# A change to a kernel

A Trainium2 kernel in raw Bass. Each change is traced through the code before it is run; then its result is given, and at the end why.

## The inputs

The reference program's inputs, by name, type and shape:

~~~text
L0_attn_x: float32 [16, 256, 128]
L0_attn_W_qkv: float32 [384, 128]
L0_attn_W_o: float32 [128, 128]
L0_ffn_ln1_g: float32 [128]
L0_ffn_ln1_b: float32 [128]
L0_ffn_ln2_g: float32 [128]
L0_ffn_ln2_b: float32 [128]
L0_ffn_wq: float32 [128, 128]
L0_ffn_bq: float32 [128]
L0_ffn_wk: float32 [128, 128]
L0_ffn_bk: float32 [128]
L0_ffn_wv: float32 [128, 128]
L0_ffn_bv: float32 [128]
L0_ffn_wo: float32 [128, 128]
L0_ffn_bo: float32 [128]
L0_ffn_gate_w: float32 [128, 8]
L0_ffn_gate_b: float32 [8]
L0_ffn_w1: float32 [8, 128, 512]
L0_ffn_b1: float32 [8, 512]
L0_ffn_w2: float32 [8, 512, 128]
L0_ffn_b2: float32 [8, 128]
L1_attn_Wqkv: float32 [384, 128]
L1_attn_bqkv: float32 [384]
L1_attn_Wout: float32 [128, 128]
L1_attn_bout: float32 [128]
L1_ffn_gate_W: float32 [8, 128]
L1_ffn_w1_e: float32 [8, 128, 512]
L1_ffn_w3_e: float32 [8, 128, 512]
L1_ffn_w2_e: float32 [8, 512, 128]
L1_ffn_w1_s: float32 [8, 128, 64]
L1_ffn_w3_s: float32 [8, 128, 64]
L1_ffn_w2_s: float32 [8, 64, 128]
~~~

## The kernel

This version passes the check below. Parts that the changes do not touch are left out, as marked.

~~~python
from contextlib import ExitStack
import concourse.bass as bass
from concourse import mybir
F32 = mybir.dt.float32
BF16 = mybir.dt.bfloat16
I32 = mybir.dt.int32
U16 = mybir.dt.uint16
ALU = mybir.AluOpType
ACT = mybir.ActivationFunctionType
AX = mybir.AxisListType.X
P = 128
SEQS, SEQ, D = 16, 256, 128
TILES = SEQS * SEQ // P
HEADS, HD = 16, 8
PAIRS = HEADS // 2
SCALE = HD ** -0.5
EPS = 1e-5
EXPERTS, FF = 8, 512
CHUNKS = FF // P
GROUPS = 4
REGION = SEQS * SEQ + P
SPARE = EXPERTS * REGION
SHARED = SPARE + EXPERTS * P
SLOTS = SHARED + SEQS * SEQ
W0 = 2 * FF
W1 = 3 * FF
B0 = FF + D
PART_ROWS = 6 * HD
# ... lines 29 to 31 left out
SHARED_BLOCKS = (0, TILES)
BLOCKS = tuple(SHARED_BLOCKS[n] + (n + 1) * TILES + EXPERTS - 1 for n in range(2))
# ... lines 34 to 38 left out
BLOCKNO = MULT128 + 32
# ... lines 40 to 42 left out
    def __init__(self, sem, per, passed=None):
        self.sem, self.per, self.passed = sem, per, passed
    def after(self, b, k=None):
        return b * self.per + (self.per if k is None else k)
def begun(b):
    return not isinstance(b, int) or b >= 0
def stand_apart(eng, count, b):
    if not isinstance(b, int):
        eng.sem_inc(count.passed, 1)
# ... lines 52 to 59 left out
        self.at = [0, self.queries[0][1]]
# ... lines 61 to 67 left out
def allocate(nc, ctx, t):
    c = Chip()
    def sb(name, shape, dt):
        return ctx.enter_context(nc.sbuf_tensor(name, shape, dt))
# ... lines 72 to 77 left out
    c.bc = sb("bc", [P, CONSTS], F32)
# ... lines 79 to 82 left out
    c.idf = sb("idf", [P, P], F32)
# ... lines 84 to 89 left out
    c.table = sb("table", [P, 2, TILES + 72], I32)
    c.padrow = sb("padrow", [P, EXPERTS], I32)
    c.zero = sb("zero", [P, D], F32)
    c.b0 = sb("b0", [P, EXPERTS * B0], BF16)
    c.three = sb("three", [P, P], BF16)
    c.ps = ctx.enter_context(nc.psum_tensor("ps", [P, 8, 512], F32))
    c.rows = nc.dram_tensor("rows", (SLOTS, D), F32).ap()
# ... lines 97 to 104 left out
def load_phase(nc, c, t):
    with ExitStack() as ctx:
        def sb(name, shape, dt):
            return ctx.enter_context(nc.sbuf_tensor(name, shape, dt))
# ... lines 109 to 121 left out
        def _(sp):
# ... lines 123 to 126 left out
            for e in range(EXPERTS):
                sp.dma_start(c.rows[SPARE + e * P:SPARE + (e + 1) * P, :], c.zero[:, :]).then_inc(loaded, 16)
# ... lines 129 to 163 left out
def run_pipeline(eng, body, last, lead=4):
# ... lines 165 to 176 left out
    def step(self, ins):
        self.k += 1
        assert self.k <= self.per, (self.sem, self.k)
        ins.then_inc(self.sem, 1)
# ... lines 181 to 184 left out
class Phase:
# ... lines 186 to 196 left out
    def sb(self, name, shape, dt=F32):
        return self.ctx.enter_context(self.nc.sbuf_tensor(f"{name}_{self.n}", shape, dt))
    def count(self, name, per):
        return Count(self.semaphore(name), per, self.passed)
    def chain(self, name, per):
        return Chain(self.semaphore(name), per, self.passed)
def spread(ap, n, at):
    return ap.unsqueeze(at).broadcast_to([*ap.shape[:at], n, *ap.shape[at:]])
class Front:
# ... lines 206 to 225 left out
    def gather(self, nc, pool, b, r):
# ... lines 227 to 234 left out
        nc.gpsimd.tensor_copy(self.idx[:, r, :, :], c.posn[:, bass.ds(b * 2, 2), :]).then_inc(self.idx_copied.sem, 1)
# ... lines 236 to 287 left out
        def step(ins):
            ch.step(ins)
            pool.wait_ge(ch.sem, ch.so_far(b))
            stand_apart(pool, ch, b)
# ... lines 292 to 318 left out
    def add_bo(self, nc, pool, b):
# ... lines 320 to 324 left out
        nc.gpsimd.tensor_tensor(a, a, spread(self.c.bc[:, BO:BO + D], 2, 1), ALU.add).then_inc(self.a_bo.sem, 1)
class Route:
    def __init__(self, ph, c, layer):
        self.c, self.layer, self.k = c, layer, layer + 1
        E = EXPERTS
        self.rows = ph.sb("rows", [P, DEEP, 2, D])
# ... lines 331 to 390 left out
    def transpose(self, nc, pe, b, r, bank):
        pe.wait_ge(self.rows_ready.sem, self.rows_ready.after(b))
        for t in range(2):
            ins = nc.tensor.transpose(bank[:, t * P:(t + 1) * P], self.rows[:, r, t, :], self.c.idf[:, :])
        ins.then_inc(self.hT_done.sem, 1)
# ... lines 396 to 411 left out
    def choices(self, nc, dve, b, bank):
        if not live(b):
            return
        c, ch, E = self.c, self.choose, EXPERTS
# ... lines 416 to 418 left out
        def step(ins):
            ch.step(ins)
            dve.wait_ge(ch.sem, ch.so_far(b))
# ... lines 422 to 435 left out
        if self.layer:
            step(nc.vector.scalar_tensor_tensor(self.place[:, :, :], self.best[:, :, :], -BIG, self.l[:, :, :],
                                                ALU.mult, ALU.add))
            first_of(self.place, self.mx2, self.next)
            step(nc.vector.tensor_tensor(self.both[:, :, :], self.best[:, :, :], self.next[:, :, :], ALU.add))
            step(nc.vector.tensor_tensor(self.ex[:, :, 0:E], self.l[:, :, :], over(self.mx[:, :]), ALU.subtract))
        ch.end()
    def gate_exp(self, nc, act, b):
        if not self.layer or not live(b):
# ... lines 445 to 448 left out
        E, c, m = EXPERTS, self.c, self.both
# ... lines 450 to 456 left out
    def take_slots(self, nc, dve, b, bank):
        if not live(b):
            return
        c, ch, E = self.c, self.slots, EXPERTS
        dve.wait_ge(self.counted.sem, self.counted.after(b))
        ch.begin()
        def step(ins):
            ch.step(ins)
            dve.wait_ge(ch.sem, ch.so_far(b))
        step(nc.vector.tensor_tensor(self.place[:, :, :], bank[:, 0:2 * E].rearrange("p (t e) -> p t e", t=2),
                                     spread(c.run[:, :], 2, 1), ALU.add))
        step(nc.vector.tensor_tensor(c.run[:, :], bank[:, 2 * E:3 * E], c.run[:, :], ALU.add))
        for k, chosen in enumerate((self.best, self.next)[:self.k]):
            step(nc.vector.tensor_tensor(self.u[:, :, :], self.place[:, :, :], chosen[:, :, :], ALU.mult))
            step(nc.vector.reduce_sum(self.slot[:, :, k], self.u[:, :, :], AX))
        if self.layer:
# ... lines 473 to 475 left out
            gates = c.gates[:, bass.ds(b * 2, 2), :]
            nc.vector.tensor_scalar(gates[:, :, 0], self.tie[:, :], 0.25, None, ALU.mult)
            step(nc.vector.tensor_tensor(self.u[:, :, :], self.ex[:, :, 0:E], self.next[:, :, :], ALU.mult))
            step(nc.vector.reduce_sum(self.mx2[:, :], self.u[:, :, :], AX))
            nc.vector.scalar_tensor_tensor(gates[:, :, 1], self.mx2[:, :], 0.25, self.tie[:, :], ALU.mult, ALU.mult)
        for k, chosen in enumerate((self.best, self.next)[:self.k]):
            nc.vector.tensor_copy(c.chosen[:, k, bass.ds(b * 2, 2), :], chosen[:, :, :])
        step(nc.vector.tensor_copy(c.slots[:, bass.ds(b * 2, 2), 0:self.k], self.slot[:, :, 0:self.k]))
        ch.end()
    def scatter(self, nc, pool, b, r):
# ... lines 486 to 490 left out
        if begun(b - 1):
            pool.wait_ge(self.scattered.sem, self.scattered.after(b - 1))
            stand_apart(pool, self.scattered, b - 1)
        nc.gpsimd.tensor_copy(self.idx[:, :, :], c.slots[:, bass.ds(b * 2, 2), :]).then_inc(self.idx_copied.sem, 1)
        pool.wait_ge(self.idx_copied.sem, self.idx_copied.after(b))
        stand_apart(pool, self.idx_copied, b)
        for k in range(self.k):
            for t in range(2):
                nc.gpsimd.indirect_dma_start(
                    out=c.rows[:, :], out_offset=bass.IndirectOffsetOnAxis(ap=self.idx[:, t, k:k + 1], axis=0),
                    in_=self.rows[:, r, t, :], in_offset=None).then_inc(self.scattered.sem, 16)
    def scatter_shared(self, nc, sp, b, r):
# ... lines 503 to 505 left out
        if begun(b - 1):
            sp.wait_ge(self.shared_out.sem, self.shared_out.after(b - 1))
        dst = self.c.rows[bass.ds(b * (2 * P) + SHARED, 2 * P), :].rearrange("(t p) d -> p t d", t=2)
        sp.dma_start(dst, self.rows[:, r, :, :]).then_inc(self.shared_out.sem, 16)
def attention_phase(nc, c, t, n, kind, terms, layer):
    with ExitStack() as ctx:
        ph = Phase(nc, ctx, n)
        which = {"full": 0, "causal": 1, "band": 2}[kind.name]
        biased = not kind.causal
        f = Front(ph, c, terms, kind.full, biased)
        rt = Route(ph, c, layer) if layer is not None else None
# ... lines 517 to 527 left out
        o = ph.sb("o", [P, 2, D])
        onT = ph.sb("onT", [P, 2 * P])
        a1 = ph.sb("a1", [P, 2, D])
        second_ps = [c.ps[:, 2 * s:2 * s + 2, :] for s in range(2)]
        first_ps = [c.ps[:, 4 + s, :] for s in range(2)]
        pv_ps, misc = c.ps[:, 6, :], c.ps[:, 7, :]
# ... lines 534 to 555 left out
        def _(sp):
# ... lines 557 to 563 left out
            def body(i, r):
# ... lines 565 to 571 left out
                if live(b):
                    sp.wait_ge(split.sem, split.after(b))
                    if begun(b - DEEP):
# ... lines 575 to 579 left out
                    if begun(b - DEEP):
                        sp.wait_ge(second_done.sem, second_done.after(b - DEEP))
                    for par in range(2):
                        row = PART_ROWS * par
                        for count in (3, 2, 1):
                            src = c.parts[rb, 0, 0:count, par]
                            sp.dma_start(c.q[row:row + HD * count, rb, :, :].rearrange("p u q -> p (u q)"),
                                         src).then_inc(operands_in.sem, 16)
                            src = c.parts[rb, 1, 3 - count:4 - count, par].broadcast_to([count, HD, PAIRS * SEQ])
                            sp.dma_start(c.k[row:row + HD * count, rb, par, :, :].rearrange("p u q -> p (u q)"),
                                         src).then_inc(operands_in.sem, 16)
                            row += HD * count
                if rt and rt.layer:
                    rt.scatter_shared(nc, sp, i - 5, (r - 5) % DEEP)
            run_pipeline(sp, body, SEQS + 4, LEAD)
            sp.wait_ge(operands_in.sem, operands_in.after(SEQS - 1))
            sp.wait_ge(max_in.sem, max_in.after(SEQS - 1))
            if rt and rt.layer:
                sp.wait_ge(rt.shared_out.sem, rt.shared_out.after(SEQS - 1))
        @block.gpsimd
        def _(pool):
            def body(i, r):
                f.gather(nc, pool, i, r)
                if live(i - 1):
# ... lines 604 to 606 left out
                    split.step(nc.gpsimd.tensor_tensor(rest[:, 0, :, :], qk[:, :, :], part[:, 0, :, :], ALU.subtract))
                    split.step(nc.gpsimd.tensor_tensor(part[:, 1, :, :], qk[:, :, :], part[:, 0, :, :], ALU.subtract))
                    pool.wait_ge(split.sem, split.so_far(i - 1))
                    stand_apart(pool, split, i - 1)
                    split.step(nc.gpsimd.tensor_tensor(part[:, 2, :, :], rest[:, 0, :, :], part[:, 1, :, :],
                                                       ALU.subtract))
# ... lines 613 to 619 left out
            run_pipeline(pool, body, SEQS + 4, LEAD)
# ... lines 621 to 623 left out
        def _(act):
            def body(i, r):
                for u in range(8):
                    b, unit = (i - 4, u + 5) if u < 3 else (i - 3, u - 3)
                    if live(b):
                        act.wait_ge(second_done.sem, second_done.after(b, unit + 1))
                        if not isinstance(b, int) or 4 * b + unit // 2 > 1:
# ... lines 631 to 633 left out
                    if u in (0, 4) and live(i - 4):
                        half = u // 4
                        if begun(i - 4):
                            act.wait_ge(pv_done.sem, pv_done.after(i - 4, 2 * half + 2))
                        if begun(i - 5):
# ... lines 639 to 642 left out
                    if u == 0 and live(i - 1):
                        act.wait_ge(qk_done.sem, qk_done.after(i - 1))
                        if begun(i - 2):
# ... lines 646 to 658 left out
                    if u == 1 and live(i - 3):
                        act.wait_ge(mT_done.sem, mT_done.after(i - 3))
                        if begun(i - 4):
# ... lines 662 to 671 left out
                    if u == 6 and live(i - 4):
                        if begun(i - 4):
# ... lines 674 to 683 left out
            run_pipeline(act, body, SEQS + 4, LEAD)
        @block.vector
        def _(dve):
            def tile(b, k):
                if kind.full:
                    return a1[:, k, :]
                return c.X[:, bass.ds(b * 2 + k, 1), :].rearrange("p a d -> p (a d)")
            def divide_tile(b, rb, qt):
# ... lines 692 to 696 left out
                if kind.band:
                    dve.wait_ge(em_done.sem, em_done.after(b))
                    e = em[:, rb, qt, :, :].rearrange("p r (j h) -> p j h r", j=4)
                    for h in range(2):
                        ins = nc.vector.scalar_tensor_tensor(den[:, :, 2 * h:2 * h + 2], e[:, :, h, :],
                                                             c.bc[:, NPAD + qt:NPAD + qt + 1],
                                                             denom[:, :, 2 * h:2 * h + 2], ALU.mult, ALU.add)
# ... lines 704 to 708 left out
                divide.step(nc.vector.tensor_tensor(o[:, qt, :].rearrange("p (j g e) -> p j g e", j=4, g=GROUPS),
                                                    turned[:, :, :, 0:HD], spread(rden[:, :, :], HD, 3), ALU.mult))
                if qt == 1:
                    divide.end()
            def body(i, r):
                for s in range(16):
                    if s == 0:
                        if live(i - 3):
                            b = i - 3
                            dve.wait_ge(first_max.sem, first_max.after(b))
                            if kind.band and begun(b - 1):
                                dve.wait_ge(em_done.sem, em_done.after(b - 1))
                            max_steps.begin()
                            if kind.band:
                                for qt in range(2):
                                    ins = nc.vector.tensor_scalar(m[:, qt, :, :], m[:, qt, :, :],
                                                                  c.bc[:, FLOOR + qt:FLOOR + qt + 1], None, ALU.max)
# ... lines 726 to 733 left out
                    if s == 9 and live(i - 1):
                        dve.wait_ge(v_done.sem, v_done.after(i - 1))
                        if begun(i - 1 - DEEP):
                            dve.wait_ge(pv_done.sem, pv_done.after(i - 1 - DEEP))
                        bv = {"full": BV0, "causal": BVZ, "band": BV1}[kind.name]
                        bias = c.bc[:, bv:bv + D].rearrange("p (h e) -> p h e", h=HEADS)
                        for k in range(2):
                            ins = nc.vector.tensor_tensor(
                                c.v[:, (r - 1) % DEEP, k, :, 0:HD],
                                misc[:, k * D:(k + 1) * D].rearrange("p (h e) -> p h e", h=HEADS), bias, ALU.add)
# ... lines 744 to 750 left out
                    if s == 14 and live(i - 4):
                        b = i - 4
                        dve.wait_ge(out_done.sem, out_done.after(b))
                        y = misc[:, 0:2 * D].rearrange("p (k d) -> p k d", k=2)
                        x = c.X[:, bass.ds(b * 2, 2), :]
                        add_steps.begin()
                        if kind.full:
                            dve.wait_ge(f.a_bo.sem, f.a_bo.after(b))
                            add_steps.step(nc.vector.tensor_tensor(a1[:, :, :], y, c.A[:, bass.ds(b * 2, 2), :], ALU.add))
                            dve.wait_ge(add_steps.sem, add_steps.so_far(b))
                            add_steps.step(nc.vector.scalar_tensor_tensor(x, a1[:, :, :], 0.5, x, ALU.mult, ALU.add))
                        else:
                            add_steps.step(nc.vector.tensor_tensor(x, y, x, ALU.add))
                            if kind.band:
                                dve.wait_ge(add_steps.sem, add_steps.so_far(b))
                                add_steps.step(nc.vector.tensor_tensor(x, x, spread(c.bc[:, BOUT:BOUT + D], 2, 1),
                                                                       ALU.add))
# ... lines 768 to 775 left out
                    if live(b):
# ... lines 777 to 779 left out
                        if s == 0:
                            if begun(b - 1):
# ... lines 782 to 785 left out
            run_pipeline(dve, body, SEQS + 4, LEAD)
        @block.tensor
        def _(pe):
            def score(out, lhsT, rhs, mask):
                nc_ins = nc.tensor.matmul(out, lhsT, rhs, start=True, stop=mask is None)
                if mask is not None:
                    at, cols_ = mask
                    nc_ins = nc.tensor.matmul(out[:, at[0]:at[1]], c.idb[:, :], cols_, start=False, stop=True)
                return nc_ins
            def first(b, rb, s):
# ... lines 796 to 799 left out
                if not isinstance(b, int) or 16 * b + s > 1:
# ... lines 801 to 811 left out
            def second(b, rb, u):
                if u == 0:
                    pe.wait_ge(max_in.sem, max_in.after(b))
                if not isinstance(b, int) or 8 * b + u > 1:
                    pe.wait_ge(exp_done.sem, exp_done.after(b, u - 1))
                for h in range(2):
                    for kt in range(2):
# ... lines 819 to 824 left out
                        at = kind.at[kt]
                        ins = score(second_ps[u % 2][:, h, at:at + count],
# ... lines 827 to 829 left out
            def values(b, rb, j):
                pe.wait_ge(exp_done.sem, exp_done.after(b, 2 * j + 2))
                if j == 0:
                    pe.wait_ge(v_taken.sem, v_taken.after(b))
                    if begun(b - 1):
# ... lines 835 to 837 left out
                for kt, lo, count, opens in kind.sums:
                    for g in range(GROUPS):
                        at = kind.at[kt] + lo - kind.queries[kt][0]
                        to = (j % 2) * SEQ + lo
                        ins = nc.tensor.matmul(pv_ps[32 * g:32 * g + 32, to:to + count],
                                               c.v[:, rb, kt, 4 * j + g, :],
                                               prob[:, (2 * j + g // 2) % 4, g % 2, at:at + count],
                                               start=opens, stop=not opens or kt == 1)
                ins.then_inc(pv_done.sem, 1)
            def body(i, r):
                for s in range(16):
# ... lines 849 to 859 left out
                    if s == 0 and live(i - 1):
                        pe.wait_ge(nT_taken.sem, nT_taken.after(i - 1))
                        for w in range(2):
                            ins = nc.tensor.matmul(misc[:, w * SEQ:(w + 1) * SEQ], c.wqkv[:, which, w * D:(w + 1) * D],
# ... lines 864 to 885 left out
                    if s == 8 and live(i - 1):
# ... lines 887 to 892 left out
                        for k in range(2):
                            ins = nc.tensor.matmul(misc[:, k * D:(k + 1) * D], nT[:, k * P:(k + 1) * P],
                                                   c.wqkv[:, which, 2 * D:3 * D], start=True, stop=True)
                        ins.then_inc(v_done.sem, 1)
                    if s in (9, 11) and live(i - 4):
                        qt = (s - 9) // 2
                        if begun(i - 4):
# ... lines 900 to 910 left out
                        for j in range(4):
                            ins = nc.tensor.transpose(misc[:, j * P:(j + 1) * P], oT[:, j, qt * P:(qt + 1) * P],
                                                      c.idf[:, :])
                        ins.then_inc(o_turned.sem, 1)
                    if s == 12 and live(i - 4):
                        pe.wait_ge(divide.sem, divide.after(i - 4))
                        for k in range(2):
                            ins = nc.tensor.transpose(misc[:, k * P:(k + 1) * P], o[:, k, :], c.idf[:, :])
                        ins.then_inc(onT_done.sem, 1)
                    if s == 13 and live(i - 4):
                        pe.wait_ge(onT_taken.sem, onT_taken.after(i - 4))
                        for k in range(2):
                            ins = nc.tensor.matmul(misc[:, k * D:(k + 1) * D], onT[:, k * P:(k + 1) * P],
                                                   c.wo[:, which, :], start=True, stop=True)
                        ins.then_inc(out_done.sem, 1)
                    if s == 15 and live(i):
# ... lines 927 to 931 left out
                        for k in range(2):
                            ins = nc.tensor.transpose(misc[:, k * P:(k + 1) * P], f.n[:, k, :], c.idf[:, :])
                        ins.then_inc(nT_done.sem, 1)
            run_pipeline(pe, body, SEQS + 4, LEAD)
def route_phase(nc, c, t, n):
    with ExitStack() as ctx:
        ph = Phase(nc, ctx, n)
        f = Front(ph, c, 1, False, False)
        rt = Route(ph, c, 1)
        hT_ps, logit_ps, count_ps = c.ps[:, 0, :], c.ps[:, 1, :], c.ps[:, 2, :]
        block = ctx.enter_context(nc.Block())
        @block.sync
        def _(sp):
            sp.dma_start(c.w[:, :], t["w1"]).then_inc(c.weights, 16)
            def body(i, r):
                rt.scatter_shared(nc, sp, i - 2, (r - 2) % DEEP)
            run_pipeline(sp, body, SEQS + 1, LEAD)
            sp.wait_ge(rt.shared_out.sem, rt.shared_out.after(SEQS - 1))
        @block.gpsimd
        def _(pool):
            def body(i, r):
# ... lines 953 to 955 left out
            run_pipeline(pool, body, SEQS + 2, LEAD)
            pool.wait_ge(rt.scattered.sem, rt.scattered.after(SEQS - 1))
        @block.vector
        def _(dve):
            def body(i, r):
# ... lines 961 to 963 left out
                if live(b):
                    dve.wait_ge(f.rs_steps.sem, f.rs_steps.after(b))
                    if begun(b - DEEP):
                        dve.wait_ge(rt.scattered.sem, rt.scattered.after(b - DEEP))
                        dve.wait_ge(rt.shared_out.sem, rt.shared_out.after(b - DEEP))
                    for k in range(2):
                        x = c.X[:, bass.ds(b * 2 + k, 1), :].rearrange("p a d -> p (a d)")
                        ins = nc.vector.tensor_scalar(rt.rows[:, rb, k, :], x, f.mv[:, k, 0:1], f.rs[:, 1, k:k + 1],
                                                      ALU.subtract, ALU.mult)
                    ins.then_inc(rt.rows_ready.sem, 1)
                f.combine(nc, dve, i, r)
            run_pipeline(dve, body, SEQS + 2, LEAD)
        @block.scalar
        def _(act):
            def body(i, r):
                rt.gate_exp(nc, act, i - 3)
                rt.take_hT(nc, act, i - 2, hT_ps)
            run_pipeline(act, body, SEQS + 2, LEAD)
        @block.tensor
        def _(pe):
            def body(i, r):
                if live(i - 3):
                    rt.counts(nc, pe, i - 3, count_ps)
                if live(i - 2):
                    rt.transpose(nc, pe, i - 2, (r - 2) % DEEP, hT_ps)
                    rt.logits(nc, pe, i - 2, logit_ps)
            run_pipeline(pe, body, SEQS + 2, LEAD)
def moe_phase(nc, c, t, n, layer):
    E = EXPERTS
    shared, blocks = SHARED_BLOCKS[layer], BLOCKS[layer]
    stride = W1 if layer else W0
    ups = layer + 1
    with ExitStack() as ctx:
        ph = Phase(nc, ctx, n)
        cnt = ph.sb("cnt", [P, E])
# ... lines 999 to 1026 stand in the diff
        def alive(b):
# ... lines 1028 to 1036 stand in the diff
            for k in range(lead + 4 * turns, blocks + 1):
                body(0, k)
        def moved(counts, turn, k):
            return counts[k % 4].sem, counts[k % 4].after(turn + k // 4)
        def table_entry(eng, which, b, top):
            return eng.value_load(c.table[0:1, which, bass.ds(b, 1)], min_val=0, max_val=top)
        @block.vector
        def _(dve):
            table.begin()
            def step(ins):
                table.step(ins)
# ... lines 1048 to 1054 stand in the diff
                                         ALU.is_gt))
            step(nc.vector.reduce_sum(nblk[:, :], over[:, :, :], AX))
# ... lines 1057 to 1075 stand in the diff
            step(nc.vector.tensor_tensor(shifts[:, :], shifts[:, :], bc(REGB, E), ALU.subtract))
            for k in range(layer + 1):
                step(nc.vector.tensor_tensor(pick[:, :, :], c.chosen[:, k, :, :], spread(shifts[:, :], TILES, 1),
                                             ALU.mult))
                step(nc.vector.reduce_sum(shift[:, :], pick[:, :, :], AX))
                nc.vector.tensor_tensor(c.posn[:, :, k], c.slots[:, :, k], shift[:, :], ALU.add)
            nc.vector.tensor_copy(c.run[:, :], bc(REGB, E))
# ... lines 1083 to 1097 stand in the diff
                                            ALU.mult).then_inc(hid_done.sem, 1)
            pipeline(dve, body)
        @block.scalar
        def _(act):
            def body(turn, k):
                i = turn * 4 + k
                if alive(i + 1):
                    act.wait_ge(up_done.sem, up_done.after(i + 1))
                    if layer:
# ... lines 1107 to 1113 stand in the diff
                    act.wait_ge(x_turned.sem, x_turned.after(i + 2))
                    if layer:
                        ins = nc.scalar.activation(xT[:, k % 2, :], xT_ps[:, 0:P], ACT.Copy)
                    else:
                        ins = nc.scalar.activation(xT[:, k % 2, :], xT_ps[:, 0:P], ACT.Identity,
                                                   bias=c.col[:, B2:B2 + 1], scale=c.col[:, G2:G2 + 1])
                    ins.then_inc(x_taken.sem, 1)
# ... lines 1121 to 1134 stand in the diff
                i = turn * 4 + k
                if alive(i + 5):
                    sp.wait_ge(x_turned.sem, x_turned.after(i + 1))
                    load(turn, k + 5)
                if alive(i - 1):
# ... lines 1140 to 1153 stand in the diff
                    c.table[0:1, 1, bass.ds(turn * 4 + first, count)], engines=[mybir.EngineType.PE],
                    min_val=0, max_val=E - 1 + layer, skip_runtime_bounds_check_because="the table holds experts only")
                for k in range(count):
                    expert[first + k] = values[k]
            def body(turn, k):
                i = turn * 4 + k
# ... lines 1160 to 1205 stand in the diff
        f = Front(ph, c, 3, False, False)
        stored = ph.count("stored", 16)
        block = ctx.enter_context(nc.Block())
        @block.gpsimd
        def _(pool):
            for b in range(SEQS):
                if b:
                    pool.wait_ge(f.y_landed.sem, f.y_landed.after(b - 1))
                f.gather(nc, pool, b, b % DEEP)
        @block.vector
        def _(dve):
            for b in range(SEQS):
                f.combine(nc, dve, b, b % DEEP)
        @block.sync
        def _(sp):
            for b in range(SEQS):
                sp.wait_ge(f.stat_steps.sem, f.stat_steps.after(b, 3))
                sp.dma_start(t["out"].rearrange("(n p) d -> p n d", p=P)[:, 2 * b:2 * b + 2, :],
                             c.X[:, 2 * b:2 * b + 2, :]).then_inc(stored.sem, 16)
            if begun(SEQS - 1):
                sp.wait_ge(stored.sem, stored.after(SEQS - 1))
def macaron(nc, t, stop=99):
    with ExitStack() as ctx:
        c = allocate(nc, ctx, t)
        load_phase(nc, c, t)
        phases = [lambda n: attention_phase(nc, c, t, n, Kind("full"), 0, 0),
                  lambda n: moe_phase(nc, c, t, n, 0),
                  lambda n: attention_phase(nc, c, t, n, Kind("causal"), 1, None),
                  lambda n: attention_phase(nc, c, t, n, Kind("full"), 0, 0),
                  lambda n: moe_phase(nc, c, t, n, 0),
                  lambda n: route_phase(nc, c, t, n),
# ... lines 1237 to 1242 left out
def lay_out(inputs):
# ... lines 1244 to 1248 left out
    def over_partitions(*rows):
        return np.ascontiguousarray(np.broadcast_to(np.concatenate(rows)[None, :], (P, sum(len(r) for r in rows))))
    turn = np.arange(D).reshape(PAIRS, 2, HD).transpose(1, 2, 0).reshape(D)
    def qkv(wq, wk, wv):
        return np.concatenate([wq[:, turn], wk[:, turn], wv], axis=1)
    l0, l1 = i["L0_attn_W_qkv"].T, i["L1_attn_Wqkv"].T
    wqkv = np.stack([qkv(i["L0_ffn_wq"], i["L0_ffn_wk"], i["L0_ffn_wv"]),
                     qkv(l0[:, 0:D], l0[:, D:2 * D], l0[:, 2 * D:]),
                     qkv(l1[:, 0:D], l1[:, D:2 * D], l1[:, 2 * D:])], axis=1)
    wo = np.stack([i["L0_ffn_wo"], i["L0_attn_W_o"].T, i["L1_attn_Wout"].T], axis=1)
    gw = np.stack([i["L0_ffn_gate_w"], i["L1_ffn_gate_W"].T], axis=1)
    def down(w):
        return w.reshape(-1, CHUNKS, P, D).transpose(2, 0, 1, 3).reshape(P, -1, FF)
    w0 = np.concatenate([i["L0_ffn_w1"].transpose(1, 0, 2), down(i["L0_ffn_w2"])], axis=2).reshape(P, -1)
    up = [np.concatenate([i[f"L1_ffn_{w}_e"].transpose(1, 0, 2), i[f"L1_ffn_{w}_s"].transpose(1, 0, 2).reshape(P, 1, FF)],
                         axis=1) for w in ("w1", "w3")]
    w1 = np.concatenate([*up, np.concatenate([down(i["L1_ffn_w2_e"]), down(i["L1_ffn_w2_s"].reshape(1, FF, D))],
# ... lines 1266 to 1275 left out
    bc = np.concatenate([over_partitions(
        i["L0_ffn_bo"], i["L0_ffn_bv"], np.zeros(D, f32), b1[2 * D:], i["L1_attn_bout"],
        i["L0_ffn_gate_b"], np.arange(8, 0, -1).astype(f32), tri8.ravel(), (np.arange(8) * REGION).astype(f32)),
        floor, pads, over_partitions((np.arange(TILES) * P).astype(f32), np.arange(72).astype(f32))], axis=1)
    col = np.stack([i["L0_ffn_ln1_g"], i["L0_ffn_ln1_b"], i["L0_ffn_bq"][turn], i["L0_ffn_bk"][turn],
                    i["L0_ffn_ln2_g"], i["L0_ffn_ln2_b"], b1[0:D][turn], b1[D:2 * D][turn]], axis=1)
# ... lines 1282 to 1307 left out
    out = {
        "x": i["L0_attn_x"].reshape(-1, D), "bc": bc, "col": col, "wqkv": wqkv, "wo": wo, "gw": gw, "w0": w0, "w1": w1,
        "b0": np.concatenate([i["L0_ffn_b1"], i["L0_ffn_b2"]], axis=1), "idf": ident, "idb": half(ident),
# ... lines 1311 to 1313 left out
def kernel(**inputs):
# ... lines 1315 to 1320 left out
    t["out"] = nc.dram_tensor("out_x", (SEQS * SEQ, D), F32, kind="ExternalOutput").ap()
    macaron(nc, t)
    r = _run(nc, [{f"in_{k}": v for k, v in arrays.items()}], core_ids=[0])
    return r.results[0]["out_x"].reshape(SEQS, SEQ, D)
~~~

## The check

Each version is built for the chip and then run in the instruction-level simulator with its race detector on. The run must end, and the outputs must be finite and agree with the reference within bounds. A version can fail by a data race, a semaphore race, a deadlock, NaN or inf, wrong values, a read of memory that it has not written, or a refusal by the build. The simulator fills memory that was never written with NaN and refuses most reads of bytes that still belong to an earlier tile. The race detector takes semaphore waits and drains, with what follows from them, as order. Queue order serves between TensorE's matmuls and transposes, except in the row-tile case below; on another engine it does not order a compute instruction's write after an earlier compute instruction's read, whatever the distance. It also counts as data races, when nothing orders them, two engines on one PSUM bank and 32-partition quadrant, reads included; two matmuls from different row tiles of one tiling mode into one bank and quadrant; and two Pool instructions in which different Q7 cores both read or both write the same 16 partitions, the cores being counted from each operand's start partition. A wait on an engine's compute instruction covers its earlier compute instructions. Most reads of SBUF or PSUM bytes last written under another tensor's name are refused, padding included.

## Change 1, to the kernel above

~~~diff
--- before.py
+++ after.py
@@ -999,28 +999,26 @@
         over = ph.sb("over", [P, E, TILES])
         nblk, ends = ph.sb("nblk", [P, E]), ph.sb("ends", [P, E])
         tri = ph.sb("tri8", [P, E, E])
-        ge, gen = ph.sb("ge", [P, 72, E]), ph.sb("gen", [P, 72, E])
-        which, start = ph.sb("which", [P, 72]), ph.sb("start", [P, 72])
-        row = ph.sb("row", [P, 72])
+        nr = blocks - shared
+        ge, gen = ph.sb("ge", [P, nr, E]), ph.sb("gen", [P, nr, E])
+        which, start = ph.sb("which", [P, nr]), ph.sb("start", [P, nr])
+        row = ph.sb("row", [P, nr])
         x_in = ph.sb("x_in", [P, 4, D])
         xT = ph.sb("xT", [P, 2, P])
         sg = ph.sb("sg", [P, 2, FF])
         hid = ph.sb("hid", [P, 2, FF])
-        hidT = ph.sb("hidT", [P, 2, FF])
         y = ph.sb("y", [P, 4, D])
         xT_ps = c.ps[:, 0, :]
         up_ps = [[c.ps[:, 1 + 2 * s + k, :] for k in range(2)] for s in range(2)]
-        hT_ps = [c.ps[:, 5 + s, :] for s in range(2)]
-        y_ps = c.ps[:, 7, :]
+        y_ps = [c.ps[:, 5 + s, 0:D] for s in range(2)]
         shifts, pick = ph.sb("shifts", [P, E]), ph.sb("pick", [P, TILES, E])
         shift = ph.sb("shift", [P, TILES])
         table = ph.chain("table", 13 + 2 * (layer + 1))
-        table_ready = ph.count("table_ready", 1)
+        table_ready, shared_ready = ph.count("table_ready", 1), ph.count("shared_ready", 1)
         padded = ph.count("padded", 16 * E)
         x_landed = [ph.count(f"x_landed{s}", 16) for s in range(4)]
         x_turned, x_taken = ph.count("x_turned", 1), ph.count("x_taken", 1)
         up_done, act_done, hid_done = ph.count("up_done", 1), ph.count("act_done", 1), ph.count("hid_done", 1)
-        h_turned, h_taken = ph.count("h_turned", 1), ph.count("h_taken", 1)
         down_done, y_taken = ph.count("down_done", 1), ph.count("y_taken", 1)
         y_out = [ph.count(f"y_out{s}", 16) for s in range(4)]
         block = ctx.enter_context(nc.Block())
@@ -1028,9 +1026,11 @@
             return not isinstance(b, int) or 0 <= b < blocks
         lead = 6
         turns = (blocks - 2 - lead) // 4
-        def pipeline(eng, body):
+        def pipeline(eng, body, before_loop=None):
             for k in range(-2, lead):
                 body(0, k)
+            if before_loop:
+                before_loop()
             with eng.Fori(0, turns) as turn:
                 for k in range(lead, lead + 4):
                     body(turn, k)
@@ -1048,7 +1048,11 @@
                 dve.wait_ge(table.sem, table.so_far(0))
             def bc(at, k):
                 return c.bc[:, at:at + k]
-            nr = blocks - shared
+            if layer:
+                nc.vector.tensor_scalar(c.table[:, 0, 0:shared], bc(BLOCKNO, shared), float(P), float(SHARED),
+                                        ALU.mult, ALU.add)
+                nc.vector.tensor_scalar(c.table[:, 1, 0:shared], bc(BLOCKNO, shared), 0.0, float(E), ALU.mult,
+                                        ALU.add).then_inc(shared_ready.sem, 1)
             nc.vector.tensor_copy(c.padrow[:, :], c.run[:, :])
             step(nc.vector.tensor_tensor(cnt[:, :], c.run[:, :], bc(REGB, E), ALU.subtract))
             step(nc.vector.tensor_tensor(over[:, :, :], spread(cnt[:, :], TILES, 2), spread(bc(MULT128, TILES), E, 1),
@@ -1057,19 +1061,15 @@
             step(nc.vector.tensor_tensor(tri[:, :, :], spread(nblk[:, :], E, 1),
                                          bc(TRI8, E * E).rearrange("p (a e) -> p a e", a=E), ALU.mult))
             step(nc.vector.reduce_sum(ends[:, :], tri[:, :, :], AX))
-            step(nc.vector.tensor_tensor(ge[:, :, :], spread(bc(BLOCKNO, 72), E, 2), spread(ends[:, :], 72, 1),
+            step(nc.vector.tensor_tensor(ge[:, :, :], spread(bc(BLOCKNO, nr), E, 2), spread(ends[:, :], nr, 1),
                                          ALU.is_ge))
-            step(nc.vector.tensor_tensor(gen[:, :, :], ge[:, :, :], spread(nblk[:, :], 72, 1), ALU.mult))
+            step(nc.vector.tensor_tensor(gen[:, :, :], ge[:, :, :], spread(nblk[:, :], nr, 1), ALU.mult))
             nc.vector.reduce_sum(which[:, :], ge[:, :, :], AX)
             step(nc.vector.reduce_sum(start[:, :], gen[:, :, :], AX))
-            step(nc.vector.tensor_tensor(start[:, :], bc(BLOCKNO, 72), start[:, :], ALU.subtract))
-            nc.vector.tensor_scalar(c.table[:, 1, shared:shared + nr], which[:, 0:nr], float(E - 1), None, ALU.min)
+            step(nc.vector.tensor_tensor(start[:, :], bc(BLOCKNO, nr), start[:, :], ALU.subtract))
+            nc.vector.tensor_scalar(c.table[:, 1, shared:shared + nr], which[:, :], float(E - 1), None, ALU.min)
             step(nc.vector.tensor_scalar(row[:, :], which[:, :], float(REGION), None, ALU.mult))
-            if layer:
-                nc.vector.tensor_scalar(c.table[:, 0, 0:shared], bc(BLOCKNO, shared), float(P), float(SHARED),
-                                        ALU.mult, ALU.add)
-                nc.vector.tensor_scalar(c.table[:, 1, 0:shared], bc(BLOCKNO, shared), 0.0, float(E), ALU.mult, ALU.add)
-            nc.vector.scalar_tensor_tensor(c.table[:, 0, shared:shared + nr], start[:, 0:nr], float(P), row[:, 0:nr],
+            nc.vector.scalar_tensor_tensor(c.table[:, 0, shared:shared + nr], start[:, :], float(P), row[:, :],
                                            ALU.mult, ALU.add).then_inc(table_ready.sem, 1)
             step(nc.vector.tensor_tensor(shifts[:, :], ends[:, :], nblk[:, :], ALU.subtract))
             step(nc.vector.tensor_scalar(shifts[:, :], shifts[:, :], float(shared), float(P), ALU.add, ALU.mult))
@@ -1083,15 +1083,12 @@
             table.end()
             def body(turn, k):
                 i = turn * 4 + k
-                if alive(i):
-                    dve.wait_ge(h_turned.sem, h_turned.after(i))
-                    nc.vector.tensor_copy(hidT[:, k % 2, :], hT_ps[k % 2]).then_inc(h_taken.sem, 1)
                 if alive(i - 1):
                     if begun(i - 1):
                         dve.wait_ge(down_done.sem, down_done.after(i - 1))
                     if k - 5 >= 0:
                         dve.wait_ge(*moved(y_out, turn, k - 5))
-                    nc.vector.tensor_copy(y[:, (k - 1) % 4, :], y_ps[:, 0:D]).then_inc(y_taken.sem, 1)
+                    nc.vector.tensor_copy(y[:, (k - 1) % 4, :], y_ps[(k - 1) % 2]).then_inc(y_taken.sem, 1)
                 if layer and alive(i + 1):
                     dve.wait_ge(act_done.sem, act_done.after(i + 1))
                     nc.vector.tensor_tensor(hid[:, (k + 1) % 2, :], sg[:, (k + 1) % 2, :], up_ps[(k + 1) % 2][1],
@@ -1107,7 +1104,7 @@
                         ins = nc.scalar.activation(sg[:, (k + 1) % 2, :], up_ps[(k + 1) % 2][0], ACT.Silu)
                     else:
                         if begun(i - 1):
-                            act.wait_ge(h_turned.sem, h_turned.after(i - 1))
+                            act.wait_ge(down_done.sem, down_done.after(i - 1))
                         ins = nc.scalar.activation(hid[:, (k + 1) % 2, :], up_ps[(k + 1) % 2][0], ACT.Relu)
                     ins.then_inc(act_done.sem, 1)
                 if alive(i + 2):
@@ -1121,14 +1118,20 @@
             pipeline(act, body)
         @block.sync
         def _(sp):
-            sp.wait_ge(table_ready.sem, table_ready.after(0))
-            for e in range(E):
-                at = sp.value_load(c.padrow[0:1, e:e + 1], min_val=0, max_val=SPARE - P)
-                sp.dma_start(c.rows[bass.ds(at, P), :], c.zero[:, :]).then_inc(padded.sem, 16)
-            sp.wait_ge(padded.sem, padded.after(0))
+            def pad():
+                sp.wait_ge(table_ready.sem, table_ready.after(0))
+                for e in range(E):
+                    at = sp.value_load(c.padrow[0:1, e:e + 1], min_val=0, max_val=SPARE - P)
+                    sp.dma_start(c.rows[bass.ds(at, P), :], c.zero[:, :]).then_inc(padded.sem, 16)
+                sp.wait_ge(padded.sem, padded.after(0))
             def load(turn, k):
-                at = table_entry(sp, 0, turn * 4 + k, SLOTS - P)
+                if layer and isinstance(turn * 4 + k, int) and k < shared:
+                    at = SHARED + k * P
+                else:
+                    at = table_entry(sp, 0, turn * 4 + k, SLOTS - P)
                 sp.dma_start(x_in[:, k % 4, :], c.rows[bass.ds(at, P), :]).then_inc(x_landed[k % 4].sem, 16)
+            if not layer:
+                pad()
             for k in range(3):
                 load(0, k)
             def body(turn, k):
@@ -1140,14 +1143,17 @@
                     if begun(i - 1):
                         sp.wait_ge(y_taken.sem, y_taken.after(i - 1))
                     sp.dma_start(c.outs[bass.ds((i - 1) * P, P), :], y[:, (k - 1) % 4, :]).then_inc(y_out[(k - 1) % 4].sem, 16)
-            pipeline(sp, body)
+            pipeline(sp, body, pad if layer else None)
             for b in range(blocks - 4, blocks):
                 sp.wait_ge(*moved(y_out, 0, b))
         @block.tensor
         def _(pe):
             hidden = hid_done if layer else act_done
             pe.wait_ge(c.weights, 16 * (layer + 1))
-            pe.wait_ge(table_ready.sem, table_ready.after(0))
+            if layer:
+                pe.wait_ge(shared_ready.sem, shared_ready.after(0))
+            else:
+                pe.wait_ge(table_ready.sem, table_ready.after(0))
             expert = {}
             def look_up(turn, first, count):
                 _, values = nc.values_load_multi_w_load_instructions(
@@ -1160,46 +1166,41 @@
                 if k == -2:
                     look_up(0, 0, lead + 1)
                 if k in (lead, lead + 4 * turns):
-                    look_up(turn, k - 1, 6)
+                    look_up(turn, k, 5)
                 if alive(i + 1):
                     e = expert[k + 1]
                     pe.wait_ge(x_taken.sem, x_taken.after(i + 1))
                     if begun(i - 1):
                         pe.wait_ge(hidden.sem, hidden.after(i - 1))
                     for w in range(ups):
-                        ins = nc.tensor.matmul(up_ps[(k + 1) % 2][w], xT[:, (k + 1) % 2, :],
-                                               c.w[:, bass.ds(e * stride + w * FF, FF)], start=True, stop=bool(layer))
-                        if not layer:
-                            ins = nc.tensor.matmul(up_ps[(k + 1) % 2][w], c.three[:, :],
-                                                   c.b0[:, bass.ds(e * B0, FF)], start=False, stop=True)
+                        for f in range(CHUNKS):
+                            out = up_ps[(k + 1) % 2][w][:, f * P:(f + 1) * P]
+                            ins = nc.tensor.matmul(out, c.w[:, bass.ds(e * stride + (w * FF + f * P), P)],
+                                                   xT[:, (k + 1) % 2, :], start=True, stop=bool(layer))
+                            if not layer:
+                                ins = nc.tensor.matmul(out, c.b0[:, bass.ds(e * B0 + f * P, P)], c.three[:, :],
+                                                       start=False, stop=True)
                     ins.then_inc(up_done.sem, 1)
                 if alive(i + 2):
                     pe.wait_ge(*moved(x_landed, turn, k + 2))
                     pe.wait_ge(x_taken.sem, x_taken.after(i + 1))
                     nc.tensor.transpose(xT_ps[:, 0:P], x_in[:, (k + 2) % 4, :], c.idf[:, :]).then_inc(x_turned.sem, 1)
                 if alive(i):
+                    e = expert[k]
                     pe.wait_ge(hidden.sem, hidden.after(i))
-                    if begun(i - 2):
-                        pe.wait_ge(h_taken.sem, h_taken.after(i - 2))
-                    for f in range(CHUNKS):
-                        ins = nc.tensor.transpose(hT_ps[k % 2][:, f * P:(f + 1) * P],
-                                                  hid[:, k % 2, f * P:(f + 1) * P], c.idf[:, :])
-                    ins.then_inc(h_turned.sem, 1)
-                if alive(i - 1):
-                    e = expert[k - 1]
-                    if begun(i - 1):
-                        pe.wait_ge(h_taken.sem, h_taken.after(i - 1))
                     if begun(i - 2):
                         pe.wait_ge(y_taken.sem, y_taken.after(i - 2))
                     for f in range(CHUNKS):
-                        ins = nc.tensor.matmul(y_ps[:, 0:D], hidT[:, (k - 1) % 2, f * P:(f + 1) * P],
+                        ins = nc.tensor.matmul(y_ps[k % 2], hid[:, k % 2, f * P:(f + 1) * P],
                                                c.w[:, bass.ds(e * stride + (ups * FF + f * D), D)], start=f == 0,
                                                stop=bool(layer) and f == CHUNKS - 1)
                     if not layer:
-                        ins = nc.tensor.matmul(y_ps[:, 0:D], c.three[:, :], c.b0[:, bass.ds(e * B0 + FF, D)],
+                        ins = nc.tensor.matmul(y_ps[k % 2], c.three[:, :], c.b0[:, bass.ds(e * B0 + FF, D)],
                                                start=False, stop=True)
                     ins.then_inc(down_done.sem, 1)
-            pipeline(pe, body)
+            def whole_table():
+                pe.wait_ge(table_ready.sem, table_ready.after(0))
+            pipeline(pe, body, whole_table)
 def final_phase(nc, c, t, n):
     with ExitStack() as ctx:
         ph = Phase(nc, ctx, n)
~~~

### Trace

1. The hunks in order.
 - Allocation: `ge, gen, which, start, row` shrink from 72 to `nr`. `hidT` goes. `hT_ps` and `y_ps` (banks 5, 6, 7) become `y_ps` at banks 5 and 6, D columns each. `h_turned` and `h_taken` go; `shared_ready` comes.
 - `pipeline` gains `before_loop`.
 - DVE table: the two layer-1 writes of `c.table[:, 0/1, 0:shared]` move to the front and signal `shared_ready`; the 72s become `nr`.
 - DVE body: the `hidT` copy goes, and `y` copies from `y_ps[(k - 1) % 2]`.
 - ACT: the layer-0 wait is now on `down_done`.
 - SP: padding moves into `pad()`, run before the loop in layer 1. The first shared loads use constant rows.
 - PE: the first wait differs by layer, and `look_up(turn, k, 5)` replaces `look_up(turn, k - 1, 6)`. The up product is four transposed chunks, down moves to block i, and `whole_table` runs before the loop.

2. Sizes. Layer 0: shared 0, blocks 0+32+7 = 39, nr 39. Layer 1: shared 32, blocks 32+64+7 = 103, nr 71. `bc(BLOCKNO, nr)` stays inside 72 constants, and `c.table` has 104 columns. `ge`, `gen`, `which`, `start` and `row` are written whole and read whole under their names. `BLOCKNO` is sliced `0:nr`, the same values the older code kept, so the table contents do not change. The moved `tensor_scalar` writes were never `step`s, so the chain length 13 + 2(layer+1) stands.

3. Does PE read the early table safely in layer 1? `look_up(0, 0, lead + 1)` reads columns 0..6 of row 1 after `shared_ready` = 1. That increment sits on the instruction writing row 1, columns 0..31. DVE later writes only columns 32..102, which are disjoint bytes. Blocks from 6 on are looked up after `whole_table` waits for `table_ready`, whose instruction follows all table writes on DVE. Each producer and reader is joined by a semaphore.

4. Expert indices. Prologue k = -2..5 uses `expert[k]` and `expert[k + 1]`, at most 6; seven entries 0..6 are loaded. In the loop k = 6..9 needs 6..10, which `look_up(turn, 6, 5)` loads. Layer 0 turns = 31//4 = 7, so the tail begins at 34 and loads 34..38; the last block is 38. Layer 1 turns = 95//4 = 23, the tail begins at 98 and loads 98..102; the last is 102. At k = 39 or 103 neither `alive(i)` nor `alive(i + 1)` holds. No key is missing, and `expert[k - 1]` is no longer read.

5. SP in layer 1. The three first loads and body loads at k = -2..5 reach blocks 0..10, all below 32. Constant `at = SHARED + k * P` equals the table's BLOCKNO·128 + SHARED. In the loop `turn * 4 + k` is a register expression, so `table_entry` is used, after `pad()` waited for `table_ready`. In the tail `k < shared` is false, and there `alive(103)` is false anyway. Could padding race with a load? The pads write at `padrow`, capped at SPARE - P, below SHARED, while loads in flight read from SHARED up. The first routed block is 32, loaded in the loop after `padded` is full. The shared rows are complete because `sp.wait_ge(rt.shared_out.sem, ...)` ends SP's part of the route phase, and of the band attention phase before the other layer-1 MoE phase. `pad` waits on DVE's table, which waits for nothing from SP, and on its own DMAs, so no cycle arises.

6. Mathematics of the transposed up product. The old output was xT.T @ W, tokens by FF. The new one for chunk f is W[:, fP:(f+1)P].T @ xT: FF rows of the chunk by tokens, in columns fP.. of the bank. Relu or Silu·product is elementwise, so `hid[:, s, fP:(f+1)P]` is what `hidT` held. Down uses it as lhsT against w2 chunk f, giving tokens by D. The dtypes pair as before: xT with `c.w`, `hid` (F32, as `hidT` was) with `c.w`, `c.b0` with `c.three`, both BF16. Offsets `e * stride + (w * FF + f * P)` stay within stride, and `e * B0 + f * P` + 128 ≤ e·B0 + 512.

7. Does swapping `c.three` and `c.b0` change the bias? The old sum is over p of three[p, token]·b0[p, ff]. The swap gives the same sum transposed, whatever `three` contains. Both were already read on all partitions, so no unwritten bytes enter.

8. Four groups in one bank. In the Trainium skill's PSUM page a first matmul clears written-bits across the whole bank on its quadrants, not the data. In layer 0 each chunk runs start, then its bias with start=False at once, and only then does the next chunk start. The bias therefore finds bits set by its own chunk's matmul and adds. Earlier chunks are complete and keep their data. Layer 1 has one matmul per chunk. The down group sits alone in bank 5 or 6, and its members are consecutive. No partial sum is lost.

9. PSUM hazards. Bank 5 + k%2 for block i was last read by DVE's copy of i-2, and PE waits `y_taken.after(i - 2)`. At i = 2 that is value 1. While DVE reads block i-1 from the other bank, PE writes bank 5 + i%2. In the loop turn·4 keeps the parity. Before up(i+1) into banks 1+2s.., PE waits `hidden.after(i - 1)`: in layer 1 `hid_done`, which follows the `act_done` wait and so covers both ACT's and DVE's reads; in layer 0 `act_done`. Closed.

10. `hid` reuse. Block i+1 overwrites block i-1, now read by down(i-1) instead of by the transposes. Layer 0: ACT waits `down_done.after(i - 1)`. Layer 1: DVE waits the same value in the `alive(i - 1)` branch, ahead of the `hid` write in the same body. At i = 1 that is value 1; at the last write, i+1 = 102, it is `down_done` for block 100. `sg` block i-1 was consumed before `hid_done(i-1)`, which PE required before `up_done(i+1)`, which ACT waits on. `xT` slot k%2 last served up(i); `x_turned(i+2)` comes later on PE and covers it.

11. Removed waits: did `h_turned` or `h_taken` guard anything else? They guarded hT banks, `hidT`, and `hid`. The first two are gone and the third is covered in step 10. `y` slots still wait on `y_out`, and `x_in` slots still wait on `x_turned`.

12. Deadlock. PE body i: up(i+1) needs hidden(i-1) and x_taken(i+1), and both ACT and DVE give theirs in body i-1 or before. Down(i) needs hidden(i): ACT body i-1 needs up_done(i) from PE body i-1 and, in layer 0, down_done(i-2) from PE body i-2. Layer 1 DVE body i-1 needs down_done(i-2) and act_done(i). y_taken(i-2) comes from that same DVE body. Every edge points to an earlier PE body. The ends agree: 39 or 103 increments each of `down_done` and `y_taken`. Only PE increments `down_done`, so a second waiter adds no ambiguity.

13. Build side. A register offset is now on the stationary operand, in fp32 and in bf16, where before it was only on the moving one. The Trainium skill does not say that this is refused. Offset expressions per block on PE grow from 7 to 13 (layer 0) and from 6 to 12 (layer 1), while live expert values fall from six to five. How registers are handed out is not visible in the printed lines. SBUF shrinks. Outputs are 128 columns within one bank, and lhsT has 128 columns.

14. No fault was found. The riskiest new access is the overwrite of `hid` two blocks on while down reads it; `act.wait_ge(down_done.sem, down_done.after(i - 1))` closes it in layer 0 and DVE's wait on the same count in layer 1. The remaining doubt is the builder's handling of dynamic stationary operands and registers. The forecast is a pass.

Verdict before the run: it passes the check (chance of passing: 87 in 100).

### Result

The version was refused by the build.

~~~text
AssertionError: a register-held lhsT / LDWEIGHTS address is not supported with float32 operands
  line 1149, in moe_phase: @block.tensor
  line 1203, in _: pipeline(pe, body, whole_table)
  line 1031, in pipeline: body(0, k)
  line 1178, in body: ins = nc.tensor.matmul(out, c.w[:, bass.ds(e * stride + (w * FF + f * P), P)],
~~~

## Trying a fix

The build refuses a float32 matmul whose lhsT address is held in a register. The quoted line passes `c.w[:, bass.ds(e * stride + (w * FF + f * P), P)]` as lhsT, and `e` comes from `look_up`, so the address is known only at run time. Change 1 set this off by exchanging operands: before, `xT` at a fixed slot was stationary and `c.w` moved. Exchanging them back would bring the transposes of `hid` back. A repair can instead give PE the chosen expert's up weights at a fixed address, ordered both ways. Pool has no work in this phase, so it can copy them into two slots. The bias's lhsT, `c.b0`, is bf16, outside the message; down's lhsT, `hid`, has fixed slots.

~~~diff
--- before.py
+++ after.py
@@ -1008,4 +1008,5 @@
         sg = ph.sb("sg", [P, 2, FF])
         hid = ph.sb("hid", [P, 2, FF])
+        w_up = ph.sb("w_up", [P, 2, ups * FF])
         y = ph.sb("y", [P, 4, D])
         xT_ps = c.ps[:, 0, :]
@@ -1021,4 +1022,5 @@
         up_done, act_done, hid_done = ph.count("up_done", 1), ph.count("act_done", 1), ph.count("hid_done", 1)
         down_done, y_taken = ph.count("down_done", 1), ph.count("y_taken", 1)
+        w_copied = ph.count("w_copied", 1)
         y_out = [ph.count(f"y_out{s}", 16) for s in range(4)]
         block = ctx.enter_context(nc.Block())
@@ -1147,4 +1149,23 @@
             for b in range(blocks - 4, blocks):
                 sp.wait_ge(*moved(y_out, 0, b))
+        @block.gpsimd
+        def _(pool):
+            def whole_table():
+                pool.wait_ge(table_ready.sem, table_ready.after(0))
+            pool.wait_ge(c.weights, 16 * (layer + 1))
+            if layer:
+                pool.wait_ge(shared_ready.sem, shared_ready.after(0))
+            else:
+                whole_table()
+            def body(turn, k):
+                i = turn * 4 + k
+                if alive(i + 2):
+                    e = table_entry(pool, 1, i + 2, E - 1 + layer)
+                    if begun(i):
+                        pool.wait_ge(up_done.sem, up_done.after(i))
+                        stand_apart(pool, up_done, i)
+                    nc.gpsimd.tensor_copy(w_up[:, k % 2, :],
+                                          c.w[:, bass.ds(e * stride, ups * FF)]).then_inc(w_copied.sem, 1)
+            pipeline(pool, body, whole_table)
         @block.tensor
         def _(pe):
@@ -1170,4 +1191,5 @@
                 if alive(i + 1):
                     e = expert[k + 1]
+                    pe.wait_ge(w_copied.sem, w_copied.after(i + 1))
                     pe.wait_ge(x_taken.sem, x_taken.after(i + 1))
                     if begun(i - 1):
@@ -1176,5 +1198,6 @@
                         for f in range(CHUNKS):
                             out = up_ps[(k + 1) % 2][w][:, f * P:(f + 1) * P]
-                            ins = nc.tensor.matmul(out, c.w[:, bass.ds(e * stride + (w * FF + f * P), P)],
+                            at = w * FF + f * P
+                            ins = nc.tensor.matmul(out, w_up[:, (k + 1) % 2, at:at + P],
                                                    xT[:, (k + 1) % 2, :], start=True, stop=bool(layer))
                             if not layer:
~~~

The float32 lhsT now has a fixed slot of `w_up`. `w_copied` orders each copy before its matmuls, and `up_done` of block i orders the overwrite for block i + 2; every wait points to an earlier body. New risks are 8 KiB per partition for `w_up` in layer 1, against 4 KiB freed with `hidT`, Pool's `value_load` and its registers, and the still untried register-held bf16 lhsT of `c.b0`. A pass is likelier than not. Chance of passing: 69 in 100.

The patched version passed the check.

The run confirms that with fixed `w_up` slots the build takes the up product, register-held bf16 `c.b0` as lhsT included, and that the results agree; the patched version was not run on a chip. The patch cures the fault for the check. It gives up 8 KiB per partition in layer 1 and adds a copy that PE awaits for each block. `stand_apart` was not tested alone.

## Why change 1 failed

The rule comes from the message: the builder takes no float32 lhsT whose address is held in a register.

Before the change the same kind of offset sat on rhs, `c.w[:, bass.ds(e * stride + w * FF, FF)]`, and lhsT was `xT[:, (k + 1) % 2, :]`, whose address is known at build time. That operand order protected the lines.

On a chip. The build refuses this version, so no program exists and nothing reaches a chip.

The trace in hindsight. Step 13 went wrong. It found the deciding fact, "A register offset is now on the stationary operand, in fp32 and in bf16, where before it was only on the moving one", and then let it stand because it knew of no refusal.

The printed code showed the contrast. Each matmul with a table-driven offset in the passing MoE phase held it on rhs, while lhsT was fixed: `xT`, `hidT` or `c.three`. Step 6 checked dtypes and offset ranges of the swapped product, but not whether each operand role accepts a register address. Step 14 named the `hid` overwrite as the riskiest access and left dynamic stationary operands as a remainder.

The numbers recount correctly: 39 and 103 blocks, 7 and 23 turns, 7 to 13 and 6 to 12 offset expressions. The patched version keeps the early table, the delayed padding and the direct `hid` path of steps 3, 5, 9, 10 and 12, and it passed. Of the two dtypes that step 13 named, only the fp32 one was refused.

To carry over. When a change swaps the operands of a matmul, or in any other way puts a new address on its lhsT, check whether that lhsT has an offset held in a register and is float32. This builder refuses that pair, though the passing kernel uses the same kind of register offset on rhs.
